# A change to a kernel

A Trainium2 kernel in raw Bass. Each change is traced through the code before it is run; then its result is given, and at the end why.

## The inputs

The reference program's inputs, by name, type and shape:

~~~text
L0_attn_x: float32 [4, 1024, 256]
L0_attn_W_Q: float32 [512, 256]
L0_attn_W_K: float32 [512, 256]
L0_attn_W_V: float32 [512, 256]
L0_attn_W_g_w: float32 [512, 256]
L0_attn_W_g_b: float32 [512]
L0_attn_W_O: float32 [256, 512]
L0_attn_decay_log: float32 [8]
L0_ffn_gate_w: float32 [8, 256]
L0_ffn_gate_up_proj: float32 [8, 2048, 256]
L0_ffn_down_proj: float32 [8, 256, 1024]
L1_attn_Wq: float32 [256, 256]
L1_attn_bq: float32 [256]
L1_attn_Wk: float32 [256, 256]
L1_attn_bk: float32 [256]
L1_attn_Wv: float32 [256, 256]
L1_attn_bv: float32 [256]
L1_ffn_w_gate: float32 [704, 256]
L1_ffn_w_up: float32 [704, 256]
L1_ffn_w_down: float32 [256, 704]
~~~

## The kernel

This version passes the check below. Parts that the changes do not touch are left out, as marked.

~~~python
from contextlib import ExitStack
import concourse.bass as bass
from concourse import mybir
F32 = mybir.dt.float32
F32R = mybir.dt.float32r
U32 = mybir.dt.uint32
I32 = mybir.dt.int32
ALU = mybir.AluOpType
ACT = mybir.ActivationFunctionType
AX = mybir.AxisListType
P = 128
B, SEQ, DM = 4, 1024, 256
# ... lines 13 to 18 stand in the diff
HV = DK + 1
NE, FI = 8, 1024
BLK = 256
NSUB = (2 * B * SEQ + NE * (P - 1)) // P
NS = NE + (NSUB - NE) % 2
NBLK = (NSUB - NS) // 2
NSLOT = NBLK + NS
STR = B * SEQ + BLK
# ... lines 27 to 41 left out
        self.sem, self.base, self.n = sem, 0, 0
    def begin(self, base):
        self.base, self.n = base, 0
    def one(self):
        self.n += 1
        return 1
# ... lines 48 to 72 left out
def build_constants(nc, g):
    with ExitStack() as ctx:
        def sem(name):
            return ctx.enter_context(nc.semaphore(name))
        def sb(name, shape, dt=F32):
            return ctx.enter_context(nc.sbuf_tensor(name, shape, dt))
        loaded, decay_in, filled, masked = sem("loaded"), sem("decay_in"), sem("filled"), sem("masked")
        clamped, lng_ready, table = sem("clamped"), sem("lng_ready"), sem("table")
        zeroed, w_hi_done, w_lo_done = sem("zeroed"), sem("w_hi_done"), sem("w_lo_done")
# ... lines 82 to 86 left out
        after = sb("after", [P, P])
# ... lines 88 to 92 left out
        with nc.Block() as block:
# ... lines 94 to 100 left out
            def _(pool):
# ... lines 102 to 105 left out
                nc.gpsimd.iota(after[:, :], [[1, P]], base=1, channel_multiplier=0,
                               allow_small_or_imprecise_dtypes=True).then_inc(filled, 1)
                nc.gpsimd.iota(left[:, :], [[0, 1]], base=P - 1, channel_multiplier=-1,
                               allow_small_or_imprecise_dtypes=True).then_inc(filled, 1)
                nc.gpsimd.iota(g.iota8[:, :], [[1, NE]], base=0, channel_multiplier=0,
                               allow_small_or_imprecise_dtypes=True).then_inc(filled, 1)
                nc.gpsimd.iota(g.region[:, :], [[STR, NE]], base=0, channel_multiplier=0,
                               allow_small_or_imprecise_dtypes=True).then_inc(filled, 1)
                nc.gpsimd.iota(g.blk_no[:, 0:NBLK], [[1, NBLK]], base=0, channel_multiplier=0,
                               allow_small_or_imprecise_dtypes=True).then_inc(filled, 1)
                nc.gpsimd.iota(g.blk_no[:, NBLK:NSLOT], [[1, NS]], base=0, channel_multiplier=0,
                               allow_small_or_imprecise_dtypes=True).then_inc(filled, 1)
                nc.gpsimd.iota(g.blk_base[:, 0:NBLK], [[BLK, NBLK]], base=-NE * STR, channel_multiplier=0,
                               allow_small_or_imprecise_dtypes=True).then_inc(filled, 1)
                nc.gpsimd.iota(g.blk_base[:, NBLK:NSLOT], [[P, NS]], base=-NE * STR, channel_multiplier=0,
# ... lines 121 to 127 stand in the diff
                nc.gpsimd.affine_select(out=g.tri[:, :], in_=g.tri[:, :], compare_op=ALU.is_gt,
                                        fill=0.0, base=0, pattern=[[1, P]],
                                        channel_multiplier=-1).then_inc(masked, 1)
                pool.wait_ge(table, 1)
                nc.gpsimd.affine_select(out=g.decay_mask[:, :, :], in_=g.decay_mask[:, :, :],
                                        compare_op=ALU.is_ge, fill=0.0, base=0,
                                        pattern=[[0, NH], [1, P]],
                                        channel_multiplier=-1).then_inc(masked, 1)
                pool.wait_ge(masked, 3)
# ... lines 137 to 143 stand in the diff
                nc.vector.memset(g.neg_half[:, :], -0.5)
# ... lines 145 to 151 stand in the diff
                    nc.vector.memset(g.diag[0:DK, 2 * HV * k:2 * HV * k + HV], 1.0)
# ... lines 153 to 164 left out
            def _(act):
# ... lines 166 to 180 left out
                for k, (hi, lo) in enumerate(g.w_cut):
                    nc.scalar.copy(hi[:, :, :], whole[k][:, :, :]).then_inc(w_hi_done, 1)
                act.wait_ge(table, 2)
class BlockPlan:
    def __init__(self, nc, sem, sb):
        self.nc = nc
        self.step, self.rows_known, self.zeroed = sem("plan_step"), sem("rows_known"), sem("rows_zeroed")
        self.needed = sb("needed", [P, NE, NT])
        self.parts = sb("parts", [P, 2, NE])
# ... lines 190 to 196 stand in the diff
        self.past = sb("past", [P, NSLOT, NE])
        self.mine = sb("mine", [P, NSLOT, NE])
        self.owner = sb("owner", [P, NSLOT])
        self.used = sb("used", [P, NSLOT])
        self.row = sb("row", [P, NSLOT])
    def on_vector(self, dve, g):
        nc = self.nc
        parts, edge, held, single = self.parts, self.edge, self.held, self.single
        placed, one_shift, tail = self.placed, self.one_shift, self.tail
        past, mine, owner, used, row = self.past, self.mine, self.owner, self.used, self.row
        n = 0
        def issued(op):
            nonlocal n
            n += 1
            op.then_inc(self.step, 1)
        def chained(op):
            issued(op)
            dve.wait_ge(self.step, n)
        def over(a, blocks):
            return a.unsqueeze(1).to_broadcast([P, blocks, NE])
# ... lines 217 to 235 left out
        issued(nc.vector.scalar_tensor_tensor(out=single[:, :, :], in0=held[:, :, :], scalar=-2.0,
                                              in1=edge[:, :, 1, :], op0=ALU.mult, op1=ALU.add))
        chained(nc.vector.tensor_tensor(placed[:, :], held[:, 1, :], held[:, 0, :], ALU.subtract))
        issued(nc.vector.tensor_tensor(past[:, NBLK:NSLOT, :], number(NBLK, NSLOT), over(single[:, 1, :], NS),
# ... lines 240 to 258 stand in the diff
        nc.vector.tensor_copy(g.blk_weight[:, :], owner[:, :])
        issued(nc.vector.tensor_tensor(used[:, :], g.blk_base[:, :], used[:, :], ALU.mult))
        chained(nc.vector.tensor_reduce(row[:, :], past[:, :, :], AX.X, ALU.add))
        chained(nc.vector.tensor_tensor(row[:, :], row[:, :], used[:, :], ALU.add))
        nc.vector.tensor_scalar(g.blk_row[:, :], row[:, :], float(NE * STR), None, ALU.add)
    def on_sync(self, sp, g):
# ... lines 265 to 273 stand in the diff
        def sem(name):
            return ctx.enter_context(nc.semaphore(name))
        def sb(name, shape, dt=F32):
            return ctx.enter_context(nc.sbuf_tensor(name, shape, dt))
# ... lines 278 to 289 left out
        yT = sb("yT", [P, B, HD])
# ... lines 291 to 296 stand in the diff
        vare = sb("vare", [P, B])
# ... lines 298 to 306 left out
        chosen = sb("chosen", [P, 2 * B])
        pick = sb("pick", [P, 2 * B, NE])
        load = sb("load", [P, B, NE])
        base = sb("base", [P, B + 1, NE])
        rank = sb("rank", [P, B, NE])
        at = sb("at", [P, 2 * B, NE])
        slot = sb("slot", [P, 2 * B])
        slot_u = sb("slot_u", [P, 2 * B], U32)
# ... lines 315 to 328 left out
        qdec_done, state_step = sem("qdec_done"), sem("state_step")
# ... lines 330 to 335 stand in the diff
            if c == 0:
# ... lines 337 to 358 left out
        def rounds(one):
            for c in range(NC + 1):
                one(c, c % 2, c == 0, c == NC)
        def rows_of(c):
            return g.rows[:, (c - 1) * B:c * B, :]
        def more(c):
            return c < NC - 1
        with nc.Block() as block:
# ... lines 367 to 551 left out
            def _(act):
# ... lines 553 to 571 left out
                def output(c):
                    for b in range(B):
                        k = b % 2
                        act.wait_ge(tr_full[k], tr_use(c, 1 + b // 2) + 1)
                        nc.scalar.copy(yT[:, b, :], tr[k][:, :]).then_inc(tr_free[k], 1)
                def turn_x1(c):
                    for k in range(2):
                        act.wait_ge(tr_full[k], tr_use(c, 3) + 1)
                        nc.scalar.copy(x1T[:, 2 * k:2 * k + 2, :, :],
                                       tr[k][:, :].rearrange("p (b d t) -> p b d t", b=2, d=KD)).then_inc(tr_free[k], 1)
# ... lines 582 to 587 stand in the diff
                    if c >= 2:
                        act.wait_ge(tanh_done, c * B - B)
                    nc.scalar.copy(x_cut[s][0][:, :, :], xT[:, :, :]).then_inc(xT_hi_done, 1)
                def one(c, s, first, last):
# ... lines 592 to 604 left out
                    if not first:
# ... lines 606 to 611 stand in the diff
            def _(dve):
                steps, route = Steps(dve_step), Steps(route_step)
                def project(c, first):
                    for u in range(2 * NM):
                        k, j = u % 2, u // 2
                        dve.wait_ge(pj_free[k], pj_use(c, k, j) + 1)
                        if not first and u == 0:
                            for odd in range(2):
                                dve.wait_ge(sc_full[odd], c * B)
# ... lines 621 to 700 left out
                def choose(c, part):
# ... lines 702 to 729 left out
                    elif part == 2:
# ... lines 731 to 737 left out
                        nc.vector.tensor_tensor(pick[:, :, :],
                                                g.iota8[:, :].unsqueeze(1).to_broadcast([P, 2 * B, NE]),
# ... lines 740 to 746 stand in the diff
                        nc.vector.tensor_tensor(load[:, :, :], both[:, :, 0, :], both[:, :, 1, :],
                                                ALU.add).then_inc(load_done, 1)
                def place(c):
                    dve.wait_ge(pj_full[1], ranks_use(c) + 1)
                    here = pj[1][:, 0:B * NE].rearrange("p (b e) -> p b e", e=NE)
                    nc.vector.tensor_copy(base[:, 0, :], g.count[:, :]).then_inc(route_step, route.one())
# ... lines 753 to 766 left out
                    nc.vector.tensor_tensor(at[:, :, :].rearrange("p (b k) e -> p b k e", k=2),
                                            pick[:, :, :].rearrange("p (b k) e -> p b k e", k=2),
                                            rank[:, :, :].unsqueeze(2).to_broadcast([P, B, 2, NE]),
                                            ALU.mult).then_inc(route_step, route.one())
                    dve.wait_ge(route_step, route.value())
# ... lines 772 to 778 stand in the diff
# ... lines 779 to 830 left out
            def _(pool):
# ... lines 832 to 840 left out
                def spread(c):
                    pool.wait_ge(var_ready, c)
                    nc.gpsimd.tensor_tensor(rstd[:, :], vare[:, :], g.neg_half[:, 0:B],
                                            ALU.pow).then_inc(rstd_done, 1)
                def carry(c, b):
# ... lines 846 to 852 left out
                    for half in range(2):
                        pool.wait_ge(st_free, c * 2 * B + 2 * b + half + 1)
                        part = g.state[:, b, 4 * HV * half:4 * HV * (half + 1)]
# ... lines 856 to 867 stand in the diff
                    pool.wait_ge(xT_hi_done, c + 1)
                    nc.gpsimd.tensor_tensor(x_cut[s][1][:, :, :], xT[:, :, :], x_cut[s][0][:, :, :].bitcast(F32),
                                            ALU.subtract).then_inc(xT_lo_done, 1)
                def one(c, s, first, last):
                    if not last:
                        decay_q(c, first)
                    if not first:
                        spread(c)
                    if not last:
                        carry(c, 0)
                    if c > 1:
                        send(c - 1)
                    if not last:
                        carry(c, 1)
                        if more(c):
                            rest_x(c + 1, 1 - s)
                        carry(c, 2)
                        carry(c, 3)
                    if last:
                        send(c)
# ... lines 888 to 890 left out
def stage_experts(nc, g):
    with ExitStack() as ctx:
        def sem(name):
            return ctx.enter_context(nc.semaphore(name))
        def sb(name, shape, dt=F32):
            return ctx.enter_context(nc.sbuf_tensor(name, shape, dt))
        def banks(name):
            return [ctx.enter_context(nc.psum_tensor(f"{name}{k}", [P, 512], F32)) for k in range(2)]
        NMF = FI // P
        PIECE = KD * 2 * P
        TB = BLK // P
        G = 512 // BLK
        NG = NMF // G
        up_raw, down_raw = sb("up_raw", [P, NMF * PIECE]), sb("down_raw", [P, NMF * DM])
        with ExitStack() as halves:
# ... lines 906 to 909 left out
            x_hi, h_hi = half("x_hi", [P, KD, BLK]), half("h_hi", [P, NMF, BLK])
# ... lines 911 to 917 stand in the diff
        y_out = sb("y_out", [P, TB, DM])
# ... lines 919 to 925 stand in the diff
# ... lines 926 to 931 left out
# ... lines 932 to 938 stand in the diff
        xT1 = [x_single[:, s, :, :] for s in range(2)]
        h1 = [h_single[:, s, :, :] for s in range(2)]
        xs1_in, stored1 = [xs_in, sem("xs1_in")], [stored, sem("y1_stored")]
# ... lines 942 to 948 stand in the diff
            one(0, True, first=True)
            with eng.Fori(1, NBLK - 1) as i:
                one(i, True)
            one(NBLK - 1, False)
        with nc.Block() as block:
            @block.sync
            def _(sp):
# ... lines 956 to 961 stand in the diff
                    half = NMF * PIECE // 2
                    for k in range(2):
                        if not first:
                            sp.wait_ge(up_lo_done, i * NG - NG + (k + 1) * NG // 2)
                        sp.dma_start(up_raw[:, k * half:(k + 1) * half],
                                     g.gupT[bass.ds(weight, P), k * half:(k + 1) * half]).then_inc(up_in[k], 16)
                    if not first:
                        sp.wait_ge(down_lo_done, i)
                    sp.dma_start(down_raw[:, :], g.downT[bass.ds(weight, P), :]).then_inc(down_in, 16)
# ... lines 971 to 976 left out
                with sp.Fori(1, NBLK) as i:
                    load(i, False)
                def load_single(s):
# ... lines 980 to 985 stand in the diff
                        if s == 0:
                            sp.wait_ge(up_lo_done, GROUPS - NG + (half + 1) * NG // 2)
                        elif s < 3:
                            sp.wait_ge(up_full, GROUPS - NG + (half + 1) * NG // 2)
                        else:
                            sp.wait_ge(up_full, GROUPS + s * 2 - 6 + half + 1)
# ... lines 992 to 1090 left out
                def one(i, more, first=False):
                    up(i, first)
                    if more:
                        turn(i + 1)
                    else:
                        turn_single(0)
                    down(i)
# ... lines 1098 to 1105 left out
            def _(act):
# ... lines 1107 to 1126 left out
                def keep_x(s):
                    act.wait_ge(up_full, GROUPS + max(s * 2 - 2, 0))
                    for d in range(KD):
                        act.wait_ge(turned, TURNS + s * 2 + d + 1)
                        nc.scalar.copy(xT1[s % 2][:, d, :], turn_ps[d][:, 0:P]).then_inc(x1_kept, 1)
                def single(s):
                    for half in range(2):
                        act.wait_ge(gate_full, GROUPS + s * 2 + half + 1)
                        act.wait_ge(gate_free, GROUPS + 2 + (s * 2 - 2 + half + 1 if s else 0))
                        nc.scalar.activation(tanh[:, half, :], gate_ps[half][:, :], ACT.Tanh,
# ... lines 1137 to 1150 stand in the diff
                            act.wait_ge(gate_full, i * NG + n + 1)
                            act.wait_ge(gate_free, i * NG + n + 1)
                            nc.scalar.activation(tanh[:, n % 2, :], gate_ps[n % 2][:, :], ACT.Tanh,
                                                 scale=0.5).then_inc(tanh_done, 1)
                        if n:
                            cut_h(i, n - 1)
                            if more:
                                act.wait_ge(up_full, i * NG + n)
                                cut_up(i + 1, n - 1)
                    if more:
# ... lines 1161 to 1175 stand in the diff
                    cut_up(0, n)
                cut_down(0)
# ... lines 1178 to 1185 stand in the diff
                    for d in range(KD):
                        dve.wait_ge(x_hi_done, i * 2 + d + 1)
                        nc.vector.tensor_tensor(x_lo[:, d, :], turn_ps[d][:, 0:BLK], x_hi[:, d, :].bitcast(F32),
                                                ALU.subtract).then_inc(x_lo_done, 1)
                def rest_h(i, n):
                    dve.wait_ge(h_hi_done, i * NG + n + 1)
# ... lines 1192 to 1230 left out
                def one(i, more):
                    for n in range(NG + 1):
                        if n < NG:
                            dve.wait_ge(tanh_done, i * NG + n + 1)
                            nc.vector.scalar_tensor_tensor(out=silu[:, n % 2, :], in0=tanh[:, n % 2, :], scalar=1.0,
                                                           in1=gate_ps[n % 2][:, :], op0=ALU.add,
                                                           op1=ALU.mult).then_inc(gate_free, 1)
                            dve.wait_ge(up_full, i * NG + n + 1)
                            dve.wait_ge(gate_free, i * NG + n + 3)
                            nc.vector.scalar_tensor_tensor(out=up_ps[n % 2][:, :], in0=silu[:, n % 2, :], scalar=0.5,
                                                           in1=up_ps[n % 2][:, :], op0=ALU.mult,
                                                           op1=ALU.mult).then_inc(h_made, 1)
                        if n:
                            rest_h(i, n - 1)
                    if more:
                        rest_x(i + 1)
# ... lines 1247 to 1253 left out
                def single(s):
                    for half in range(2):
# ... lines 1256 to 1261 left out
                        dve.wait_ge(up_full, GROUPS + s * 2 + half + 1)
                        dve.wait_ge(gate_free, GROUPS + 2 + s * 2 + half + 1)
                        dve.wait_ge(y_full, OUTS + max(s - 1, 0))
                        nc.vector.scalar_tensor_tensor(out=h1[s % 2][:, half * HALF_M:(half + 1) * HALF_M, :],
# ... lines 1266 to 1292 stand in the diff
                    some(0, piece)
                with dve.Fori(0, PARTS) as piece:
# ... lines 1295 to 1304 left out
            def _(pool):
                def rest_up(i, n):
                    pool.wait_ge(up_hi_done, i * NG + n + 1)
                    tiles = slice(n * G, (n + 1) * G)
                    nc.gpsimd.tensor_tensor(up_lo[:, tiles, :],
                                            up_raw[:, n * G * PIECE:(n + 1) * G * PIECE].rearrange(
                                                "p (m n) -> p m n", m=G),
                                            up_hi[:, tiles, :].bitcast(F32), ALU.subtract).then_inc(up_lo_done, 1)
                def rest_down(i):
# ... lines 1314 to 1323 stand in the diff
            return ctx.enter_context(nc.semaphore(name))
        def sb(name, shape, dt=F32):
            return ctx.enter_context(nc.sbuf_tensor(name, shape, dt))
        def banks(name):
            return [ctx.enter_context(nc.psum_tensor(f"{name}{k}", [P, 512], F32)) for k in range(2)]
# ... lines 1329 to 1345 stand in the diff
        qk_full, qk_free, v_full, v_free = sem("qk_full"), sem("qk_free"), sem("v_full"), sem("v_free")
        def rounds(eng, one):
            for s in range(2):
                one(s, s, 0, True)
            with eng.Fori(1, NC // 2) as j:
                for s in range(2):
                    one(2 * j + s, s, j, False)
        with nc.Block() as block:
            @block.sync
# ... lines 1355 to 1386 stand in the diff
                def add_bias(c):
                    for k in range(2):
                        dve.wait_ge(v_full, c * 2 + k + 1)
                        nc.vector.tensor_tensor(g.v[:, bass.ds(c * B + 2 * k, 2), :],
                                                v_ps[k][:, :].rearrange("p (b n) -> p b n", b=2),
                                                bv[:, :].unsqueeze(1).to_broadcast([P, 2, DM]),
                                                ALU.add).then_inc(v_free, 1)
                def one(c, s, j, first):
# ... lines 1395 to 1401 stand in the diff
                            in1=g.rows[:, c * B + b, :], op0=ALU.mult, op1=ALU.add)
# ... lines 1403 to 1408 left out
                    last.then_inc(combined, 1)
# ... lines 1410 to 1498 left out
def stage_attention_and_ffn(nc, g):
    NKF = (FF + P - 1) // P
    LASTK = FF - (NKF - 1) * P
# ... lines 1502 to 1506 left out
        def sem(name):
            return ctx.enter_context(nc.semaphore(name))
        def sb(name, shape, dt=F32):
            return ctx.enter_context(nc.sbuf_tensor(name, shape, dt))
        xs, xm, xq = sb("xs4", [P, DM]), sb("xm", [P, DM]), sb("xq", [P, DM])
# ... lines 1512 to 1563 left out
        shift_done, finished, stored = sem("shift_done4"), sem("finished4"), sem("stored4")
# ... lines 1565 to 1570 left out
        def rounds(one):
            for t in range(NT):
                one(t, t % 2, lambda n: n <= t, min(NT - 1 - t, 2))
# ... lines 1574 to 1698 left out
                def one(t, s, back, ahead):
                    if back(5):
                        centre(t - 5, 1 - s)
                    for part in range(4):
                        if back(4):
                            finish(t - 4, s, part)
                        if ahead == 2:
                            round_x(t + 2, part)
                    silu_gate(t)
                    times_up(t)
                    if t in (0, 2):
                        moments(NT - 2 + t // 2, 0)
                        moments(NT - 2 + t // 2, 1)
                    for part in range(4):
                        scale_h(t, s, part)
                        if part < 3 and ahead == 2:
                            round_x(t + 2, 4 + part)
# ... lines 1716 to 1788 left out
                def spread(t):
                    pool.wait_ge(var_ready, t + 1)
                    if t >= 2:
                        pool.wait_ge(finished, t - 1)
                    nc.gpsimd.tensor_tensor(rstd[:, t % 2:t % 2 + 1], vare[:, :], g.neg_half[:, 0:1],
                                            ALU.pow).then_inc(rstd_done, 1)
                def one(t):
                    a, m = ha[:, t % 2, :], hm[:, t % 2, :]
                    if t >= 4:
                        spread(t - 4)
                    pool.wait_ge(h_size, t + 1)
                    nc.gpsimd.tensor_scalar(m, m, FLOOR * CARRY, None, ALU.max).then_inc(pool_step, 1)
                    pool.wait_ge(pool_step, t * 3 + 1)
                    nc.gpsimd.tensor_tensor(a, a, m, ALU.add).then_inc(pool_step, 1)
                    pool.wait_ge(pool_step, t * 3 + 2)
                    nc.gpsimd.tensor_tensor(a, m, a, ALU.subtract).then_inc(pool_step, 1)
                    pool.wait_ge(pool_step, t * 3 + 3)
                    if t >= 2:
                        pool.wait_ge(h_turned, t - 1)
                    nc.gpsimd.tensor_tensor(by_block(hq[:, t % 2, :]), by_block(a),
                                            spread_out(hscale[:, t % 2, :], P, FF // QB),
                                            ALU.mult).then_inc(hq_done, 1)
# ... lines 1811 to 1920 left out
                def one(t, s, back, ahead):
                    pe.wait_ge(xT_done, t + 1)
                    product(t, s, gateT, gate_ps, silu_done, gate_full)
                    if ahead:
                        turn_x(t + 1, back)
                    product(t, s, upT, up_ps, h_done, up_full)
                    if t == 0:
                        weigh(NT - 1)
                    if back(2):
                        turn_h(t - 2, s)
                    if back(3):
                        down(t - 3, 1 - s)
# ... lines 1933 to 2067 left out
def build(nc, ins, out):
    with ExitStack() as ctx:
        def sb(name, shape, dt=F32):
            return ctx.enter_context(nc.sbuf_tensor(name, shape, dt))
        g = Shared(ins)
# ... lines 2073 to 2092 stand in the diff
            def sb1(name, shape, dt=F32):
# ... lines 2094 to 2123 left out
        rows, cols = w.shape
# ... lines 2125 to 2155 left out
~~~

## The check

Each version is built for the chip and then run in the instruction-level simulator with its race detector on. The run must end, and the outputs must be finite and agree with the reference within bounds. A version can fail by a data race, a semaphore race, a deadlock, NaN or inf, wrong values, a read of memory that it has not written, or a refusal by the build. The simulator fills memory that was never written with NaN and refuses most reads of bytes that still belong to an earlier tile.

## Change 1, to the kernel above

~~~diff
--- before.py
+++ after.py
@@ -13,6 +13,8 @@
 NT = B * SEQ // P
 NC = SEQ // P
 KD = DM // P
+ROW = DM + 4
+NOWHERE = 2 * B * SEQ
 NH, DK = 8, 64
 HD = NH * DK
 NM = HD // P
@@ -121,7 +123,9 @@
                                allow_small_or_imprecise_dtypes=True).then_inc(filled, 1)
                 nc.gpsimd.iota(g.tile_at[:, :], [[P, NT]], base=0, channel_multiplier=0,
                                allow_small_or_imprecise_dtypes=True).then_inc(filled, 1)
-                pool.wait_ge(filled, 12)
+                nc.gpsimd.iota(g.sent_rows[:, :, DM], [[2 * P, NT]], base=0, channel_multiplier=2,
+                               allow_small_or_imprecise_dtypes=True).then_inc(filled, 1)
+                pool.wait_ge(filled, 13)
                 nc.gpsimd.affine_select(out=g.ident[:, :], in_=g.ident[:, :], compare_op=ALU.not_equal,
                                         fill=1.0, base=0, pattern=[[-1, P]],
                                         channel_multiplier=1).then_inc(masked, 1)
@@ -137,7 +141,8 @@
             @block.vector
             def _(dve):
                 nc.vector.memset(g.ones[:, :], 1.0)
-                nc.vector.memset(g.zero_rows[:, :], 0.0)
+                nc.vector.memset(g.zero_rows[:, :, 0:DM], 0.0)
+                nc.vector.memset(g.zero_rows[:, :, DM:ROW], float(NOWHERE))
                 nc.vector.memset(g.state[:, :, :], 0.0)
                 nc.vector.memset(g.vaug[:, :, :], 1.0)
                 nc.vector.memset(g.count[:, :], 0.0)
@@ -145,7 +150,7 @@
                 nc.vector.memset(g.diag[:, :], 0.0).then_inc(zeroed, 1)
                 dve.wait_ge(decay_in, 16)
                 nc.vector.tensor_scalar(decay[:, :], decay[:, :], -40.0, None, ALU.max).then_inc(clamped, 1)
-                dve.wait_ge(filled, 12)
+                dve.wait_ge(filled, 13)
                 nc.vector.tensor_scalar(rel[:, :], rel[:, :], 0.0, None, ALU.max).then_inc(clamped, 1)
                 dve.wait_ge(zeroed, 1)
                 for k in range(2):
@@ -190,7 +195,7 @@
         self.ends = sb("ends", [P, 2, 2, NE])
         self.edge = sb("edge", [P, 2, 2, NE])
         self.held, self.single = sb("held", [P, 2, NE]), sb("single", [P, 2, NE])
-        self.placed = sb("placed", [P, NE])
+        self.placed, self.held_rows, self.pair_shift = (sb(n, [P, NE]) for n in ("placed", "held_rows", "pair_shift"))
         self.one_shift = sb("one_shift", [P, NE])
         self.tail = sb("tail", [P, NE])
         self.tail_u = sb("tail_u", [P, NE], U32)
@@ -240,19 +245,17 @@
                                        ALU.is_ge))
         issued(nc.vector.tensor_tensor(mine[:, NBLK:NSLOT, :], number(NBLK, NSLOT), over(single[:, 0, :], NS),
                                        ALU.is_ge))
-        issued(nc.vector.scalar_tensor_tensor(out=g.held_rows[:, :], in0=placed[:, :], scalar=float(BLK),
+        issued(nc.vector.scalar_tensor_tensor(out=self.held_rows[:, :], in0=placed[:, :], scalar=float(BLK),
                                               in1=g.region[:, :], op0=ALU.mult, op1=ALU.add))
-        chained(nc.vector.scalar_tensor_tensor(out=g.pair_shift[:, :], in0=edge[:, 0, 0, :], scalar=-float(BLK),
+        chained(nc.vector.scalar_tensor_tensor(out=self.pair_shift[:, :], in0=edge[:, 0, 0, :], scalar=-float(BLK),
                                                in1=g.region[:, :], op0=ALU.mult, op1=ALU.add))
         issued(nc.vector.tensor_reduce(owner[:, :], past[:, :, :], AX.X, ALU.add))
         issued(nc.vector.scalar_tensor_tensor(out=one_shift[:, :], in0=single[:, 0, :], scalar=-float(P),
-                                              in1=g.held_rows[:, :], op0=ALU.mult, op1=ALU.add))
+                                              in1=self.held_rows[:, :], op0=ALU.mult, op1=ALU.add))
         chained(nc.vector.tensor_tensor(mine[:, :, :], mine[:, :, :], past[:, :, :], ALU.subtract))
         issued(nc.vector.tensor_scalar(owner[:, :], owner[:, :], float(NE - 1), float(P), ALU.min, ALU.mult))
         issued(nc.vector.tensor_reduce(used[:, :], mine[:, :, :], AX.X, ALU.add))
-        issued(nc.vector.scalar_tensor_tensor(out=g.single_move[:, :], in0=one_shift[:, :], scalar=-float(NBLK * BLK),
-                                              in1=g.pair_shift[:, :], op0=ALU.add, op1=ALU.subtract))
-        issued(nc.vector.tensor_tensor(past[:, 0:NBLK, :], mine[:, 0:NBLK, :], over(g.pair_shift[:, :], NBLK),
+        issued(nc.vector.tensor_tensor(past[:, 0:NBLK, :], mine[:, 0:NBLK, :], over(self.pair_shift[:, :], NBLK),
                                        ALU.mult))
         chained(nc.vector.tensor_tensor(past[:, NBLK:NSLOT, :], mine[:, NBLK:NSLOT, :], over(one_shift[:, :], NS),
                                         ALU.mult))
@@ -265,9 +268,9 @@
         sp.wait_ge(self.rows_known, 1)
         for e in range(NE):
             r = sp.value_load(self.tail_u[0:1, e:e + 1], min_val=0, max_val=NE * STR)
-            sp.dma_start(g.dispatch[bass.ds(r, P), :], g.zero_rows[:, 0:DM]).then_inc(self.zeroed, 16)
-        sp.dma_start(g.dispatch[NE * STR:NE * STR + BLK, :].rearrange("(p r) d -> p (r d)", p=P),
-                     g.zero_rows[:, :]).then_inc(self.zeroed, 16)
+            sp.dma_start(g.dispatch[bass.ds(r, P), :], g.zero_rows[:, 0, :]).then_inc(self.zeroed, 16)
+        sp.dma_start(g.dispatch[NE * STR:NE * STR + BLK, :].rearrange("(p r) d -> p r d", p=P),
+                     g.zero_rows[:, :, :]).then_inc(self.zeroed, 16)
         sp.wait_ge(self.zeroed, 16 * (NE + 1))
 def stage_linear_attention(nc, g):
     with ExitStack() as ctx:
@@ -291,6 +294,7 @@
         den = sb("den", [P, 2, NH])
         add = sb("add", [P, 2, 4 * HV])
         pre = sb("pre", [P, B, DM])
+        rows_again = sb("rows_again", [P, B, ROW])
         x1T = sb("x1T", [P, B, KD, P])
         stats = sb("stats", [P, B, 6])
         mv = sb("mv", [P, B, 2])
@@ -330,6 +334,7 @@
         dve_step, route_step, y_done = sem("dve_step"), sem("route_step"), sem("y_done")
         var_ready, rstd_done, x1_done = sem("var_ready"), sem("rstd_done"), sem("x1_done")
         expl_done = sem("expl_done")
+        copied, placed = sem("rows_copied"), sem("places_made")
         begun = sem("begun")
         load_done, slot_done, sent = sem("load_done"), sem("slot_done"), sem("sent")
         def pj_use(c, k, j):
@@ -582,6 +587,11 @@
                 def router(c):
                     act.wait_ge(pj_free[0], logits_use(c) + 1)
                     nc.scalar.activation(expl[:, :, :], shifted[:, :, :], ACT.Exp).then_inc(expl_done, 1)
+                def again(c):
+                    act.wait_ge(x1_done, c)
+                    if c > 1:
+                        act.wait_ge(sent, (c - 1) * 32 * B)
+                    nc.scalar.copy(rows_again[:, :, 0:DM], rows_of(c)).then_inc(copied, 1)
                 def cut_x(c, s):
                     if c:
                         act.wait_ge(xT_in, c * 16)
@@ -606,6 +616,8 @@
                         router(c)
                     if not last:
                         project_vg(c, 3, first)
+                    if not first:
+                        again(c)
                 cut_x(0, 0)
                 rounds(one)
             @block.vector
@@ -740,7 +752,6 @@
                                                 chosen[:, :].unsqueeze(2).to_broadcast([P, 2 * B, NE]),
                                                 ALU.is_equal).then_inc(route_step, route.one())
                         dve.wait_ge(route_step, route.value())
-                        nc.vector.tensor_copy(g.expert_of[:, (c - 1) * 2 * B:c * 2 * B], chosen[:, :])
                         nc.vector.tensor_tensor(g.share[:, (c - 1) * B:c * B, :], best[:, :, 0:2],
                                                 two[:, :].unsqueeze(2).to_broadcast([P, B, 2]), ALU.mult)
                         both = pick[:, :, :].rearrange("p (b k) e -> p b k e", k=2)
@@ -772,7 +783,6 @@
                     nc.vector.tensor_reduce(slot[:, :], at[:, :, :], AX.X,
                                             ALU.add).then_inc(route_step, route.one())
                     dve.wait_ge(route_step, route.value())
-                    nc.vector.tensor_copy(g.slot_of[:, (c - 1) * 2 * B:c * 2 * B], slot[:, :])
                     if c > 1:
                         dve.wait_ge(sent, (c - 1) * 32 * B)
                     nc.vector.tensor_copy(slot_u[:, :], slot[:, :]).then_inc(slot_done, 1)
@@ -856,12 +866,19 @@
                         nc.gpsimd.tensor_tensor(part, part, add[:, half, :], ALU.add).then_inc(state_step, 1)
                 def send(c):
                     pool.wait_ge(begun, 1)
+                    if c > 1:
+                        pool.wait_ge(sent, (c - 1) * 32 * B)
+                    nc.gpsimd.tensor_tensor(rows_again[:, :, DM], g.sent_rows[:, (c - 1) * B:c * B, DM], g.ones[:, 0:B],
+                                            ALU.add).then_inc(placed, 1)
+                    pool.wait_ge(placed, c)
+                    pool.wait_ge(copied, c)
                     pool.wait_ge(slot_done, c)
                     for b in range(B):
                         for k in range(2):
                             a = 2 * b + k
+                            row = rows_again[:, b, :] if k else g.sent_rows[:, (c - 1) * B + b, :]
                             nc.gpsimd.indirect_dma_start(
-                                out=g.dispatch, in_=rows_of(c)[:, b, :], in_offset=None,
+                                out=g.dispatch, in_=row, in_offset=None,
                                 out_offset=bass.IndirectOffsetOnAxis(ap=slot_u[:, a:a + 1], axis=0)
                             ).then_inc(sent, 16)
                 def rest_x(c, s):
@@ -911,7 +928,8 @@
         up_one, up_two = sb("up_one", [P, NMF * PIECE]), sb("up_two", [P, NMF * PIECE])
         down_one, down_two = sb("down_one", [P, NMF * DM]), sb("down_two", [P, NMF * DM])
         x_single, h_single = sb("x_single", [P, 2, KD, P]), sb("h_single", [P, 2, NMF, P])
-        xs = sb("xs", [P, TB, DM])
+        xs = sb("xs", [P, TB, ROW])
+        ids, ids_single = sb("ids", [P, 4, TB], U32), sb("ids_single", [P, NS], U32)
         x_lo, h_lo = sb("x_lo", [P, KD, BLK], F32R), sb("h_lo", [P, NMF, BLK], F32R)
         tanh = sb("tanh", [P, 2, G * BLK])
         silu = sb("silu", [P, 2, G * BLK])
@@ -919,7 +937,6 @@
         ROUND = 9
         PARTS = 4
         wa, wm = sb("wa", [P, NR * DM // PARTS]), sb("wm", [P, NR * DM // PARTS])
-        moved = sb("moved", [P, 3, 2 * NT])
         wscale, wover = sb("wscale", [P, P // PARTS]), sb("wover", [P, P // PARTS])
         gate_ps, up_ps, y_ps, turn_ps = banks("gate_ps"), banks("up_ps"), banks("y_ps"), banks("turn_ps")
         xs_in, down_in = sem("xs_in"), sem("down_in")
@@ -932,7 +949,7 @@
         up_full, h_made = sem("up_full"), sem("h_made")
         tanh_done, h_hi_done, h_lo_done = sem("tanh_dn"), sem("h_hi_done"), sem("h_lo_done")
         y_full, y_free, stored = sem("y_full"), sem("y_free"), sem("y_stored")
-        move_step = sem("move_step")
+        ids_taken = sem("ids_taken")
         HALF_M = NMF // 2
         ups = [a.rearrange("p (m n) -> p m n", m=NMF) for a in (up_raw[:, :], up_one[:, :], up_two[:, :])]
         downs = [a.rearrange("p (m n) -> p m n", m=NMF) for a in (down_raw[:, :], down_one[:, :], down_two[:, :])]
@@ -942,7 +959,7 @@
         up1_in = [up_in, [sem("up1_in1")] * 2, [sem("up1_in2")] * 2]
         down1_in = [down_in, sem("down1_in1"), sem("down1_in2")]
         x1_kept, h1_done = sem("x1_kept"), sem("h1_done")
-        TURNS, GROUPS, OUTS, LOADS = NBLK * 2, NBLK * NG, NBLK * TB, NBLK * 16
+        TURNS, GROUPS, OUTS, LOADS, STORED = NBLK * 2, NBLK * NG, NBLK * TB, NBLK * 16, NBLK * TB * 16
         def by_tile(a):
             return a.rearrange("p (m i) -> p m i", i=P)
         def blocks(eng, one):
@@ -956,6 +973,8 @@
                 def load(i, first):
                     row = sp.value_load(g.blk_row[0:1, bass.ds(i, 1)], min_val=0, max_val=NE * STR)
                     sp.wait_ge(turned, i * 2)
+                    if not first:
+                        sp.wait_ge(ids_taken, i)
                     sp.dma_start(xs[:, :, :], g.dispatch[bass.ds(row, BLK), :].rearrange("(t p) d -> p t d", p=P)
                                  ).then_inc(xs_in, 16)
                     weight = sp.value_load(g.blk_weight[0:1, bass.ds(i, 1)], min_val=0, max_val=(NE - 1) * P)
@@ -980,6 +999,7 @@
                     k = s % 3
                     row = sp.value_load(g.blk_row[0:1, NBLK + s:NBLK + s + 1], min_val=0, max_val=NE * STR)
                     sp.wait_ge(turned, TURNS + max(s * 2 - 2, 0))
+                    sp.wait_ge(ids_taken, NBLK + max(s - 1, 0))
                     sp.dma_start(xs[:, s % 2, :], g.dispatch[bass.ds(row, P), :]).then_inc(xs1_in[s % 2], 16)
                     weight = sp.value_load(g.blk_weight[0:1, NBLK + s:NBLK + s + 1], min_val=0, max_val=(NE - 1) * P)
                     for half in range(2):
@@ -1137,14 +1157,11 @@
                                              scale=0.5).then_inc(tanh_done, 1)
                     if s + 1 < NS:
                         keep_x(s + 1)
-                    act.wait_ge(stored, LOADS)
+                    act.wait_ge(stored, STORED)
                     if s >= 2:
-                        act.wait_ge(stored1[s % 2], (0 if s % 2 else LOADS) + s // 2 * 16)
+                        act.wait_ge(stored1[s % 2], (0 if s % 2 else STORED) + s // 2 * 16)
                     act.wait_ge(y_full, OUTS + s + 1)
                     nc.scalar.copy(y_out[:, s % 2, :], y_ps[s % 2][:, 0:DM]).then_inc(y_free, 1)
-                    act.wait_ge(y_free, OUTS + s + 1)
-                    row = NBLK * BLK + s * P
-                    act.dma_start(g.expert_out[row:row + P, :], y_out[:, s % 2, :]).then_inc(stored1[s % 2], 16)
                 def one(i, more, first=False):
                     for n in range(NG + 1):
                         if n < NG:
@@ -1161,15 +1178,12 @@
                         cut_x(i + 1)
                     else:
                         keep_x(0)
-                    act.wait_ge(stored, i * 16)
+                    act.wait_ge(stored, i * TB * 16)
                     for t in range(TB):
                         act.wait_ge(y_full, i * TB + t + 1)
                         nc.scalar.copy(y_out[:, t, :], y_ps[t][:, 0:DM]).then_inc(y_free, 1)
                     if more:
                         cut_down(i + 1)
-                    act.wait_ge(y_free, i * TB + TB)
-                    act.dma_start(g.expert_out[bass.ds(i * BLK, BLK), :].rearrange("(t p) d -> p t d", p=P),
-                                  y_out[:, :, :]).then_inc(stored, 16)
                 cut_up(0, 0)
                 cut_x(0)
                 for n in range(1, NG):
@@ -1178,8 +1192,6 @@
                 blocks(act, one)
                 for s in range(NS):
                     single(s)
-                act.wait_ge(stored, LOADS + (NS + 1) // 2 * 16)
-                act.wait_ge(stored1[1], NS // 2 * 16)
             @block.vector
             def _(dve):
                 def rest_x(i):
@@ -1266,27 +1278,7 @@
                                                        in0=by_tile(silu[:, half, :]), scalar=0.5,
                                                        in1=by_tile(up_ps[half][:, :]), op0=ALU.mult,
                                                        op1=ALU.mult).then_inc(h1_done, 1)
-                def find_rows():
-                    n = 0
-                    def chained(op):
-                        nonlocal n
-                        n += 1
-                        op.then_inc(move_step, 1)
-                        dve.wait_ge(move_step, n)
-                    is_expert, of_expert = (a[:, 0:2 * NT * NE].rearrange("p (a e) -> p a e", e=NE) for a in (wa, wm))
-                    chained(nc.vector.tensor_tensor(is_expert, g.expert_of[:, :].unsqueeze(2).to_broadcast([P, 2 * NT, NE]),
-                                                    g.iota8[:, :].unsqueeze(1).to_broadcast([P, 2 * NT, NE]),
-                                                    ALU.is_equal))
-                    for k, table in enumerate((g.held_rows, g.single_move, g.pair_shift)):
-                        chained(nc.vector.tensor_tensor(of_expert, is_expert,
-                                                        table[:, :].unsqueeze(1).to_broadcast([P, 2 * NT, NE]), ALU.mult))
-                        chained(nc.vector.tensor_reduce(moved[:, k, :], of_expert, AX.X, ALU.add))
-                    chained(nc.vector.tensor_tensor(moved[:, 0, :], g.slot_of[:, :], moved[:, 0, :], ALU.is_ge))
-                    chained(nc.vector.tensor_tensor(moved[:, 1, :], moved[:, 1, :], moved[:, 0, :], ALU.mult))
-                    chained(nc.vector.tensor_tensor(moved[:, 2, :], moved[:, 2, :], moved[:, 1, :], ALU.add))
-                    chained(nc.vector.tensor_tensor(g.slot_of[:, :], g.slot_of[:, :], moved[:, 2, :], ALU.subtract))
                 nc.vector.memset(silu[:, :, :], 0.0).then_inc(gate_free, 2)
-                find_rows()
                 rest_x(0)
                 some(0, 0)
                 with dve.Fori(1, PARTS) as piece:
@@ -1314,10 +1306,44 @@
                     pool.wait_ge(down_hi_done, i + 1)
                     nc.gpsimd.tensor_tensor(down_lo[:, :, :], down_raw[:, :].rearrange("p (m n) -> p m n", m=NMF),
                                             down_hi[:, :, :].bitcast(F32), ALU.subtract).then_inc(down_lo_done, 1)
-                with pool.Fori(0, NBLK) as i:
+                def take_ids(i):
+                    pool.wait_ge(xs_in, i * 16 + 16)
+                    if i >= 4:
+                        pool.wait_ge(stored, (i - 3) * TB * 16)
+                    nc.gpsimd.tensor_copy(ids[:, i % 4, :], xs[:, :, DM]).then_inc(ids_taken, 1)
+                def hand_back(i):
+                    pool.wait_ge(ids_taken, i + 1)
+                    pool.wait_ge(y_free, i * TB + TB)
+                    for t in range(TB):
+                        nc.gpsimd.indirect_dma_start(
+                            out=g.by_token, in_=y_out[:, t, :], in_offset=None,
+                            out_offset=bass.IndirectOffsetOnAxis(ap=ids[:, i % 4, t:t + 1], axis=0)
+                        ).then_inc(stored, 16)
+                def take_single(s):
+                    pool.wait_ge(xs1_in[s % 2], (0 if s % 2 else LOADS) + s // 2 * 16 + 16)
+                    nc.gpsimd.tensor_copy(ids_single[:, s:s + 1], xs[:, s % 2, DM:DM + 1]).then_inc(ids_taken, 1)
+                def hand_back_single(s):
+                    pool.wait_ge(ids_taken, NBLK + s + 1)
+                    pool.wait_ge(y_free, OUTS + s + 1)
+                    nc.gpsimd.indirect_dma_start(
+                        out=g.by_token, in_=y_out[:, s % 2, :], in_offset=None,
+                        out_offset=bass.IndirectOffsetOnAxis(ap=ids_single[:, s:s + 1], axis=0)
+                    ).then_inc(stored1[s % 2], 16)
+                for i in range(NBLK):
+                    take_ids(i)
                     for n in range(NG):
                         rest_up(i, n)
+                    if i:
+                        hand_back(i - 1)
                     rest_down(i)
+                take_single(0)
+                hand_back(NBLK - 1)
+                for s in range(NS):
+                    if s + 1 < NS:
+                        take_single(s + 1)
+                    hand_back_single(s)
+                pool.wait_ge(stored, STORED + (NS + 1) // 2 * 16)
+                pool.wait_ge(stored1[1], NS // 2 * 16)
 def stage_combine(nc, g):
     with ExitStack() as ctx:
         def sem(name):
@@ -1329,17 +1355,15 @@
         whole = [sb(name, [P, KD, DM]) for name in ("wq1T", "wk1T", "wv1T")]
         w_cut = [[sb(name + part, [P, KD, DM], F32R) for part in ("_hi", "_lo")] for name in ("wq1", "wk1", "wv1")]
         bq, bk, bv = sb("bq1", [P, KD]), sb("bk1", [P, KD]), sb("bv1", [P, DM])
-        slot_u = sb("slot_g", [P, 2, 2 * B], U32)
         y = sb("y_back", [P, 2, 2 * B, DM])
         pre = sb("pre2", [P, B, DM])
         x2 = sb("x2", [P, B, DM])
         x2T = [sb("x2T_hi", [P, KD, B * P], F32R), sb("x2T_lo", [P, KD, B * P], F32R)]
         stats, mv = sb("stats2", [P, B, 6]), sb("mv2", [P, B, 2])
         vare, rstd, pause = sb("vare2", [P, B]), sb("rstd2", [P, B]), sb("pause2", [P, 1])
-        pause_pool = sb("pause2p", [P, 1])
         turn_ps, qk_ps, v_ps = banks("turn2_ps"), banks("qk_ps"), banks("v_ps")
         weights_in, w_hi_done, w_lo_done = sem("weights_in"), sem("w_hi_done2"), sem("w_lo_done2")
-        slots_ready, gathered = sem("slots_ready"), [sem("gathered0"), sem("gathered1")]
+        answers_in = [sem("answers_in0"), sem("answers_in1")]
         combined, dve_step = sem("combined"), sem("dve_step2")
         var_ready, rstd_done, x2_done = sem("var_ready2"), sem("rstd_done2"), sem("x2_done")
         turned, x_hi_done, x_lo_done, kept = sem("turned2"), sem("x_hi_done2"), sem("x_lo_done2"), sem("kept2")
@@ -1355,32 +1379,23 @@
             def _(sp):
                 loads = [(w[:, :, :], src) for w, src in zip(whole, (g.Wq1T, g.Wk1T, g.Wv1T))]
                 loads += [(bq[:, :], g.bq1), (bk[:, :], g.bk1), (bv[:, :], g.bv1.partition_broadcast(P))]
+                def load_answers(c):
+                    sp.wait_ge(combined, max(c - 1, 0))
+                    sp.dma_start(y[:, c % 2, :, :].rearrange("p (b k) d -> p b (k d)", k=2),
+                                 g.answers[c]).then_inc(answers_in[c % 2], 16)
+                load_answers(0)
                 for dst, src in loads:
                     sp.dma_start(dst, src).then_inc(weights_in, 16)
+                for c in range(1, NC):
+                    load_answers(c)
             @block.gpsimd
             def _(pool):
-                def one(c, s, j, first):
-                    if not first:
-                        pool.wait_ge(gathered[s], j * 128)
-                    nc.gpsimd.tensor_copy(slot_u[:, s, :], g.slot_of[:, bass.ds(c * 2 * B, 2 * B)]
-                                          ).then_inc(slots_ready, 1)
-                    pool.wait_ge(slots_ready, c + 1)
-                    if not first:
-                        pool.wait_ge(combined, c - 1)
-                    nc.gpsimd.tensor_tensor(pause_pool[:, :], g.neg_half[:, 0:1], g.neg_half[:, 1:2], ALU.add)
-                    for a in range(2 * B):
-                        nc.gpsimd.indirect_dma_start(
-                            out=y[:, s, a, :], out_offset=None, in_=g.expert_out,
-                            in_offset=bass.IndirectOffsetOnAxis(ap=slot_u[:, s, a:a + 1], axis=0)
-                        ).then_inc(gathered[s], 16)
-                    if not (first and s == 0):
-                        spread(c)
                 def spread(c):
                     pool.wait_ge(var_ready, c)
                     nc.gpsimd.tensor_tensor(rstd[:, :], vare[:, :], g.neg_half[:, 0:B],
                                             ALU.pow).then_inc(rstd_done, 1)
-                rounds(pool, one)
-                spread(NC)
+                for c in range(NC):
+                    spread(c + 1)
             @block.vector
             def _(dve):
                 steps = Steps(dve_step)
@@ -1395,7 +1410,7 @@
                     steps.begin(c * 3)
                     if not (first and s == 0):
                         dve.wait_ge(x2_done, c)
-                    dve.wait_ge(gathered[s], j * 128 + 128)
+                    dve.wait_ge(answers_in[s], j * 16 + 16)
                     for b in range(B):
                         last = nc.vector.scalar_tensor_tensor(
                             out=pre[:, b, :], in0=y[:, s, 2 * b, :], scalar=g.share[:, c * B + b, 0:1],
@@ -2073,20 +2088,19 @@
         g.out = out
         g.out_rows = out.rearrange("b (c p) d -> c p b d", p=P)
         g.x_rows = g.x.rearrange("(b c p) d -> c p b d", c=NC, p=P)
-        g.dispatch = nc.dram_tensor("dispatch", ((NE + 1) * STR, DM), F32, kind="Internal").ap()
-        g.expert_out = nc.dram_tensor("expert_out", (NBLK * BLK + NS * P, DM), F32, kind="Internal").ap()
-        g.rows = sb("rows", [P, NT, DM])
+        g.dispatch = nc.dram_tensor("dispatch", ((NE + 1) * STR, ROW), F32, kind="Internal").ap()
+        g.by_token = nc.dram_tensor("by_token", (NOWHERE + 2, DM), F32, kind="Internal").ap()
+        g.answers = g.by_token[0:NOWHERE, :].rearrange("(c b p k) d -> c p b (k d)", b=B, p=P, k=2)
+        g.sent_rows = sb("rows", [P, NT, ROW])
+        g.rows = g.sent_rows[:, :, 0:DM]
         g.share = sb("share", [P, NT, 2])
-        g.slot_of = sb("slot_of", [P, 2 * NT])
-        g.expert_of = sb("expert_of", [P, 2 * NT])
         g.count = sb("count", [P, NE])
         g.ident = sb("ident", [P, P])
         g.iota8 = sb("iota8", [P, NE])
         g.region = sb("region", [P, NE])
         g.blk_no, g.blk_base, g.tile_at = sb("blk_no", [P, NSLOT]), sb("blk_base", [P, NSLOT]), sb("tile_at", [P, NT])
-        g.held_rows, g.pair_shift, g.single_move = (sb(n, [P, NE]) for n in ("held_rows", "pair_shift", "single_move"))
         g.neg_half = sb("neg_half", [P, NT])
-        g.zero_rows = sb("zero_rows", [P, BLK // P * DM])
+        g.zero_rows = sb("zero_rows", [P, BLK // P, ROW])
         g.blk_row = sb("blk_row", [P, NSLOT], U32)
         g.blk_weight = sb("blk_weight", [P, NSLOT], U32)
         with ExitStack() as first:
~~~

### Trace

1. Hunks in order.
- Constants `ROW = DM + 4` = 260 and `NOWHERE` = 8192.
- Constants stage: a new iota writes `g.sent_rows[:, :, DM]`, the waits on `filled` become 13, and `zero_rows` becomes [P, 2, 260].
- BlockPlan: `held_rows` and `pair_shift` become private, and `single_move` goes.
- Zeroing DMAs in `on_sync` take 260 columns.
- Attention stage: new `rows_again` and semaphores `copied` and `placed`; `again(c)` on Scalar; `send(c)` sends 260-wide rows; `expert_of` and `slot_of` copies go.
- Experts: `xs` widened, `ids`, `ids_single`, `ids_taken`; stores move from Scalar to Pool scatters into `by_token`; `find_rows` goes.
- Combine: gathers become plain loads `load_answers` with `answers_in`.
- Build: `dispatch`, `by_token`, `answers`, `sent_rows`, and `g.rows` as a view of columns 0:256.

2. Sizes. NT = 32, NC = 8. NSUB = 9208 // 128 = 71, NS = 8 + 63 % 2 = 9, NBLK = 31, NSLOT = 40, STR = 4352. TB = 2, so STORED = 31*2*16 = 992. LOADS = 496.

3. Do the ids match the readback? The iota gives 256*tile + 2*p = 2*(128*tile + p). `send` adds 1 for k = 1. `answers` splits rows as `(c b p k)`, giving ((4c+b)*128+p)*2+k, and tile is 4c+b. `y[:, s, 2*b, :]` then receives k = 0. The last id is 8191, and 8192 fits in 8194 rows. The two layouts agree.

4. Who writes each byte that is now sent? The source is `g.sent_rows[:, (c - 1) * B + b, :]` for k = 0, columns 0 to 259. Columns 0:256 come through `g.rows`. Column 256 comes from the iota. Columns 257, 258 and 259 need a writer. The name `sent_rows` is new, and its printed writes are only that iota; `g.rows` is cut at `0:DM`, so old writers through it cannot reach them. For k = 1 the source is `rows_again[:, b, :]`: Scalar writes `[:, :, 0:DM]` and Pool writes `[:, :, DM]`. Columns 257:260 have no writer there either. By contrast `zero_rows[:, :, DM:ROW]` is filled over all four. So the first `send(1)` reads three words per row from `sent_rows` that nothing has written. This stays open as a finding.

5. Does the garbage reach arithmetic? `dispatch` rows carry it to `xs[:, :, 257:260]`. Pool reads `xs[:, :, DM]` only, and PE's transposes are left out but serve 256 columns. The outputs would probably stay finite, so the fault is the DMA's read itself, not a value later.

6. `send` ordering. For c = 2, Pool waits `sent` 128 before rewriting column 256 of `rows_again`, and Scalar waits the same before columns 0:256. Pool waits `placed` 2, `copied` 2, `slot_done` 2. Could this lock? `again(c)` is the last item of Scalar's round c and needs `send(c-1)`, which Pool issues in round c after `carry(c, 0)`. `send(c-1)` needs `copied` c-1, from the previous Scalar round. At c = 8, Pool runs `send(7)`, then `send(8)`, and `again(8)` needs only 896. No cycle. The increments of `x1_done` per round are left out.

7. Experts, `xs` reuse. `load(1)` waits `ids_taken` 1, `load(30)` waits 30, `load_single(0)` and `(1)` wait 31, `load_single(2)` waits 32, which is `take_single(0)`; single 2 reuses half 0. Closed by `sp.wait_ge(ids_taken, NBLK + max(s - 1, 0))`.

8. `ids` has four slots. `take_ids(4)` waits `stored` 32, block 0's two scatters. Could block 1 help fill 32? `hand_back(1)` follows `y_free` 4, and Scalar's copies for block 1 wait `act.wait_ge(stored, i * TB * 16)` = 32. So the full total comes first. The DMA page of the Trainium skill warns about two in-flight DMAs sharing a semaphore below the full count; only full totals are awaited here.

9. Expert deadlock. Middle trip i = 15 on Pool: `take_ids(15)`, `rest_up(15)`, `hand_back(14)`, `rest_down(15)`. `hand_back(14)` needs Scalar's copies for block 14, which need `stored` 448 from `hand_back(13)`, issued in trip 14. `rest_down(15)` needs `cut_down(15)`, right after those copies. `turn(16)` needs `load(16)`, which needs `ids_taken` 16 from trip 15's start. At the end, `take_single(0)` precedes `hand_back(30)` and needs only `turned` 62 and `ids_taken` 31. Single s+1 is taken before single s is returned; its load needs `turned` 62+2s, the turn of single s-1. No cycle on printed lines. Final totals are 992+80 and 64: five even and four odd singles.

10. Row 8192. Padding rows all name it, so one scatter can repeat it and scatters of singles s and s+1 can be in flight together. The Trainium skill's DMA page says one duplicate's data lands; `answers` stops at 8192 exclusive, so nobody reads that row. Values are unharmed. A detector resolving row addresses might call it a write-write race: `hand_back_single(1)` waits for no completion of single 0's scatter. Possible, and later than step 4.

11. Combine. `load_answers(2)` waits `combined` 1 and refills slot 0; DVE waits `answers_in[0]` 16, then 32. Each slot has its own semaphore. The pool's `spread(c + 1)` waits `var_ready`. The loads begin after Pool's closing waits on `stored` and `stored1[1]`.

12. Legality and space. Pool touches SBUF only (`xs`, `ids`, `rows_again`), never PSUM. A float to U32 copy is held in fp32 exactly up to 8192. `rows_again` costs 4160 bytes; the stage total cannot be formed.

13. Weighing. Dependencies, id arithmetic and counts hold in printed code. The row 8192 collision is possible and late. The read of columns 257:260 of `sent_rows` and `rows_again` happens on every schedule at the first send, under a check that counts reads of unwritten memory. The remaining uncertainty is whether a DMA that only carries such bytes is refused. The forecast is a failure by reading never-written memory.

Verdict before the run: it reads memory that it has not written, or goes out of bounds (chance of passing: 45 in 100).

### Result

The version read memory that it had not written, or went out of bounds.

~~~text
RuntimeError: Attempt to read data for sbuf tensor rows (id: 6) accessed memory that's partially uninitialized
~~~

## Trying a fix

Step 4 found this fault. The message's `rows` is the tensor name of `g.sent_rows`, "partially uninitialized" in columns 257 to 259. The repair must write those columns, and the same three in `rows_again`. Widening the two existing column writes keeps their present waits.

~~~diff
--- before.py
+++ after.py
@@ -124,5 +124,5 @@
                 nc.gpsimd.iota(g.tile_at[:, :], [[P, NT]], base=0, channel_multiplier=0,
                                allow_small_or_imprecise_dtypes=True).then_inc(filled, 1)
-                nc.gpsimd.iota(g.sent_rows[:, :, DM], [[2 * P, NT]], base=0, channel_multiplier=2,
+                nc.gpsimd.iota(g.sent_rows[:, :, DM:ROW], [[2 * P, NT], [0, ROW - DM]], base=0, channel_multiplier=2,
                                allow_small_or_imprecise_dtypes=True).then_inc(filled, 1)
                 pool.wait_ge(filled, 13)
@@ -869,5 +869,6 @@
                     if c > 1:
                         pool.wait_ge(sent, (c - 1) * 32 * B)
-                    nc.gpsimd.tensor_tensor(rows_again[:, :, DM], g.sent_rows[:, (c - 1) * B:c * B, DM], g.ones[:, 0:B],
+                    nc.gpsimd.tensor_tensor(rows_again[:, :, DM:ROW], g.sent_rows[:, (c - 1) * B:c * B, DM:ROW],
+                                            g.ones[:, 0:B].unsqueeze(2).to_broadcast([P, B, ROW - DM]),
                                             ALU.add).then_inc(placed, 1)
                     pool.wait_ge(placed, c)
~~~

All four extra columns of both sources now have a writer before the first send, and column 256 keeps its value. Counts on `filled` and `placed` and the space stay as they were. The new risk is small: a two-dimension iota pattern and a broadcast operand on Pool. A later fault could still show, chiefly the scatters of padding rows to row 8192, which can be in flight together; that weighs most. Chance of passing: 66 in 100.

The patched version failed with a data race.

~~~text
RaceCondition: Single-core race (core 0)
WRITE(by_token) without proper synchronization with prior op WRITE(by_token) that updates y_stored to 1008, but this WRITE only waited on y_stored >= 992. Both are SDMA packets (numbered per (queue, engine) ring, over the whole run, in the order their producers registered them): prior is packets on SWDGE queue 0 (qPoolDynamic) engines 1,2,3,4,5,6,7,8,9,10,11,12,13,14,15 (#126 on engine 0); current is packets on SWDGE queue 0 (qPoolDynamic) engines 0,1,2,3,4,5,6,7,8,9,10,11,12,13,14,15 (#127 on engine 0): the two DMAs spray these bytes over their engines differently (or the simulator does not k [cut]
[cut]
~~~

### A second try, on top of the first

The first fault is gone: the sends read written columns, and the race that it hid now shows, as step 10 suspected. The prior write takes `y_stored` from 992, which is STORED, to 1008, so it is single 0's scatter. The current write, which waited only for 992, is single 1's: `hand_back_single(1)` waits for `ids_taken` and `y_free` alone. Padding rows in both name row 8192, and their packets run on many engines, where no order holds. The change's scatters set this off, since the old stores went to separate rows. Each scatter must wait for the full count of the one before it. The same slip stands in `hand_back`: in an unused pair block both halves name row 8192, so its second scatter needs the wait too.

~~~diff
--- before.py
+++ after.py
@@ -1317,4 +1317,5 @@
                     pool.wait_ge(y_free, i * TB + TB)
                     for t in range(TB):
+                        pool.wait_ge(stored, (i * TB + t) * 16)
                         nc.gpsimd.indirect_dma_start(
                             out=g.by_token, in_=y_out[:, t, :], in_offset=None,
@@ -1327,4 +1328,6 @@
                     pool.wait_ge(ids_taken, NBLK + s + 1)
                     pool.wait_ge(y_free, OUTS + s + 1)
+                    if s:
+                        pool.wait_ge(stored1[(s - 1) % 2], (STORED if s % 2 else 0) + (s + 1) // 2 * 16)
                     nc.gpsimd.indirect_dma_start(
                         out=g.by_token, in_=y_out[:, s % 2, :], in_offset=None,
~~~

Every scatter into `by_token` now starts after the previous one has landed: single 1 waits for 1008, single 2 for 16 on `stored1[1]`, single 3 for 1024. Each wait is on a scatter that Pool issued earlier and that needs nothing later, so no cycle arises. Repeats of row 8192 inside one DMA remain, but no printed reader uses that row, and the message names two DMAs. A still later fault in the combine stage is the main risk. Chance of passing: 77 in 100.

The patched version passed the check.

The run confirms both repairs together; no run tested the wait in `hand_back` alone, and the patched version was not run on a chip. The message printed for the first try names only singles, and the lines that count the pair blocks are partly left out. Nothing printed shows that an unused pair block arose, so the wait in `hand_back` rests on reading the code. The patch cures the race by ordering the scatters, and gives up the overlap of the two halves of a block and of neighbouring singles, even where no row repeats. Row 8192 can still repeat inside one scatter; distinct spare rows would mend that.

## Why change 1 failed

The rule that decides the first fault comes from the message: a copy that merely carries unwritten bytes counts as a read. Before the change the rows were `DM` wide and were sent at that width, so no unwritten tail went along.

For that fault only the checker objects, as far as the printed code shows. The three words travel through `dispatch` into `xs`, and the printed reader of the tail takes only column `DM`. The lines that turn `xs` are left out. No chip run was made.

The second fault has its own rule: a write after an earlier write is not ordered, neither within one ring nor across engines, so a scatter that may repeat a row must come after the earlier one's completion, as by a wait for its full count. Before the change each single was stored at its own `row = NBLK * BLK + s * P` of `expert_out`, and such stores could overlap in time safely. `answers` stops before row 8192, so this race spoils no value that is read back.

The trace in hindsight. The forecast was right. Step 4 decided it by asking who writes columns 257 to 259. The result settles step 13's doubt: a DMA that only carries such bytes is refused.

Step 10's collision between scatters was real: the first try's run stopped on it. Step 10 names only the singles, though the two scatters of an unused pair block share the row as well. The patched version orders both.

Step 9 is false in "needs only `turned` 62 and `ids_taken` 31": `load_single(0)` also queues on sync behind `load(30)`, whose weight load waits `down_lo_done` 30. `rest_down(29)` meets that, so no cycle follows.

Steps 5, 6 and 11 lean on left-out lines: the turning of `xs`, the increments of `x1_done`, and the stage boundary.

To carry over. When a row is widened past its payload and then sent whole by DMA, check that every added word has a writer in each source buffer before the first send, even words no consumer reads. When padding rows share one spare destination row, order the scatters that may name it, or give each its own.
